# A change to a kernel

A Trainium2 kernel in raw Bass. Each change is traced through the code before it is run; then its result is given, and at the end why.

## The inputs

From the reference program:

~~~python
kernel_name = 'mk_gnn_ffn_d2_gnn_r16_4bb171'
~~~

The reference program's inputs, by name, type and shape:

~~~text
x: float32 [6250, 256]
src: int32 [100000]
dst: int32 [100000]
edge_attr_4: float32 [100000, 4]
edge_weight: float32 [100000]
L0_gnn_W1: float32 [256, 512]
L0_gnn_b1: float32 [512]
L0_gnn_W2: float32 [512, 256]
L0_gnn_b2: float32 [256]
L0_ffn_router_w: float32 [8, 256]
L0_ffn_w1: float32 [8, 256, 256]
L0_ffn_b1: float32 [8, 256]
L0_ffn_w2: float32 [8, 256, 256]
L0_ffn_b2: float32 [8, 256]
L1_gnn_mlp_w: float32 [5, 512, 256]
L1_gnn_mlp_b: float32 [5, 256]
L1_gnn_ew1: float32 [5, 1, 128]
L1_gnn_ew2: float32 [5, 3, 128]
L1_gnn_bn_g: float32 [5, 256]
L1_gnn_bn_b: float32 [5, 256]
L1_ffn_W_gat: float32 [256, 16]
L1_ffn_att_src: float32 [4, 4]
L1_ffn_att_dst: float32 [4, 4]
L1_ffn_b_gat: float32 [16]
L1_ffn_ln_gamma: float32 [16]
L1_ffn_ln_beta: float32 [16]
L1_ffn_W1: float32 [4, 256, 512]
L1_ffn_b1: float32 [4, 512]
L1_ffn_W2: float32 [4, 512, 256]
L1_ffn_b2: float32 [4, 256]
L1_ffn_edge_index: int32 [2, 65536]
~~~

## The kernel

This version passes the check below. Parts that the changes do not touch are left out, as marked.

~~~python
from contextlib import ExitStack
import concourse.bass as bass
from concourse import mybir
F32 = mybir.dt.float32
I32 = mybir.dt.int32
BF16 = mybir.dt.bfloat16
F16 = mybir.dt.float16
F32R = mybir.dt.float32r
ALU = mybir.AluOpType
ACT = mybir.ActivationFunctionType
AX = mybir.AxisListType
ds = bass.ds
P = 128
N, D = 6250, 256
NT = -(-N // P)
NP = NT * P
FB = D // P
# ... lines 18 to 24 left out
GT = 7
NG = NT // GT
GW = GT * P
# ... lines 28 to 35 left out
HX = HEADS * XD
XB = 8
LN_EPS = 1e-5
BN_EPS = 1e-5
BIG = 1e30
START = 1
# ... lines 42 to 53 left out
RA, RC, RD = 3, 6, 2
HW_N, HG = 20, 2
# ... lines 56 to 63 left out
NQ = LQ + HQ
# ... lines 65 to 79 left out
    return sum(pairs_in(n) for n in range(l))
def chunks_before(l):
    return sum(chunks_in(n) for n in range(l))
class Chain:
    def __init__(self, eng, sem, base=0):
        self.eng, self.sem, self.n = eng, sem, base
    def __call__(self, ins, wait=True):
        self.n = self.n + 1
        ins.then_inc(self.sem, 1)
        if wait:
            self.eng.wait_ge(self.sem, START + self.n)
def hold(eng):
    eng.nop(nofuse=True)
class Shared:
    pass
class Space:
    def __init__(self, nc, ctx, sems, name):
        self.nc, self.ctx, self.sems, self.name = nc, ctx, sems, name
    def sb(self, name, shape, dt=F32):
        return self.ctx.enter_context(self.nc.sbuf_tensor(f"{self.name}_{name}", shape, dt))[:]
    def ps(self, name, shape):
        return self.ctx.enter_context(self.nc.psum_tensor(f"{self.name}_{name}", shape, F32))[:]
    def sem(self, name, dma=False, pool_dma=False):
        handle = self.nc.alloc_semaphore(f"{self.name}_{name}")
        if not pool_dma:
            self.sems.append(handle)
        if not (dma or pool_dma):
            self.nc.sync.sem_inc(handle, START)
        return handle
class Sort:
    def __init__(self, sp, sh, T, nchunks, key, rec, row, cw, one, cuts=(), keys=NT, win=None):
        parts, self.one, self.keys = P, one, keys
        self.sh, self.parts, self.T, self.nchunks = sh, parts, T, nchunks
# ... lines 113 to 118 left out
        self.by = self.win
# ... lines 120 to 125 left out
        self.after = sp.sb("after", [lanes, nchunks])
# ... lines 127 to 133 left out
        self.link, self.summed, self.turned = sp.sem("link"), sp.sem("summed"), sp.sem("turned")
# ... lines 135 to 137 left out
        sh, parts = self.sh, self.parts
        link = Chain(dve, self.link)
# ... lines 140 to 147 left out
        before, keys = link.n, self.keys
# ... lines 149 to 158 left out
        link = Chain(dve, self.link, before + keys)
# ... lines 160 to 176 left out
        sh = self.sh
# ... lines 178 to 187 left out
        sh, parts, n_t, before = self.sh, self.parts, t1 - t0, link.n
# ... lines 189 to 215 left out
        link = Chain(dve, self.link, before + keys * per)
# ... lines 217 to 228 left out
        sh, parts = self.sh, self.parts
# ... lines 230 to 234 left out
        sh = self.sh
# ... lines 236 to 248 left out
        self.by, self.srcs = sp.sb("by", [P, T]), srcs
# ... lines 250 to 264 left out
        self.total, self.before = sp.sb("total", [P, 1]), self.sums[:, self.spare + 8:self.spare + 9]
# ... lines 266 to 272 left out
        sh, row = self.sh, slice(PAIR_ROW, PAIR_ROW + 1)
# ... lines 274 to 311 left out
        sh, keys, row = self.sh, self.keys, slice(PAIR_ROW, PAIR_ROW + 1)
        ends = self.ends[:, 1:keys + 1]
        last, cut, begin = (self.marks[:, n, :] for n in range(3))
# ... lines 315 to 377 left out
        nc.tensor.matmul(self.before, self.sh.below, self.total, start=True, stop=True).then_inc(self.ranked, 1)
        super().pe(nc, pe)
    def _tables_pe(self, nc, pe):
        sh = self.sh
# ... lines 382 to 401 left out
    def __init__(self, sp, T, row, rec, table, last_lanes=P):
        self.T, self.row, self.rec, self.table, self.last_lanes = T, row, rec, table, last_lanes
        self.written = [sp.sem(f"written{h}", pool_dma=True) for h in range(RINGS)]
# ... lines 405 to 430 left out
    def __init__(self, sp, nchunks, nodes, table, width, place=True):
        self.table, self.width = table, width
        self.turns = nchunks // SU
        self.nodes = nodes
        self.rows = [sp.sb(f"rows{s}", [P, U, width]) for s in range(S)] if place else None
        self.here = [sp.sem(f"here{s}", pool_dma=True) for s in range(S)]
        self.used = sp.sem("used")
# ... lines 438 to 448 left out
    def __init__(self, sp, sh, g, edges, cw, agg, agge=None, place=True, by=None):
        self.by = by
        self.sh, self.g, self.edges, self.cw, self.agg, self.agge = sh, g, edges, cw, agg, agge
        self.hot = [sp.sb(f"hot{s}", [P, U, P]) for s in range(S)] if place else None
        self.turns = g.turns
        self.hot_ready = sp.sem("hot_ready")
        self.bank = [sp.ps(f"bank{u}", [P, 512]) for u in range(U)]
        self.added = [sp.sem(f"added{u}") for u in range(U)]
        if agge is not None:
            self.edge_added = sp.sem("edge_added")
    def dve(self, nc, dve, it0, edge_terms, more_turns=0, more=None):
        turns = self.turns
        def turn(i, last):
            for s in range(S):
                if s + 1 < S:
                    self._matrices(nc, dve, it0 + i, i, s + 1, edge_terms)
                elif not last:
                    self._matrices(nc, dve, it0 + i + 1, i + 1, 0, edge_terms)
                self._sums(nc, dve, it0 + i, i, s, edge_terms)
# ... lines 468 to 520 left out
        self.flat, self.listed = flat, listed
# ... lines 522 to 526 left out
        self.raw = sp.sb("raw", [P, SU, RC])
        self.raw_here = [sp.sem(f"raw_here{s}", dma=True) for s in range(S)]
        self.landed, self.copied, self.attr_made = sp.sem("landed"), sp.sem("copied"), sp.sem("attr_made")
# ... lines 530 to 532 left out
    def dve(self, nc, dve, l, edge_terms, after_set):
        turns = self.turns_in(l)
        self._matrices(nc, dve, l, 0, 0, edge_terms)
        for i in range(turns):
            for s in range(S):
                if s + 1 < S:
                    self._matrices(nc, dve, l, i, s + 1, edge_terms)
                elif i + 1 < turns:
                    self._matrices(nc, dve, l, i + 1, 0, edge_terms)
                self._sums(nc, dve, pairs_before(l) // SU + i, i, s, edge_terms)
                after_set(i, s)
# ... lines 544 to 561 left out
        it = pairs_before(l) // SU + i
# ... lines 563 to 631 left out
        self.sh, self.table = sh, table
# ... lines 633 to 642 left out
        self.stored = [sp.sem(f"stored{j}", dma=True) for j in range(2)]
# ... lines 644 to 695 left out
    def sp(self, nc, sp):
        for w in range(HK):
            at = w // NT * GCODES
            sp.wait_ge(self.taken, START + w + 1)
            hold(sp)
            sp.dma_start(self.table[w % NT, :, at:at + GCODES], self.kept[w % 2]).then_inc(self.stored[w % 2], 16)
        for j in range(2):
            sp.wait_ge(self.stored[j], len(range(j, HK, 2)) * 16)
class Dense:
    SPAN = 2
    GROUPS = -(-NT // SPAN)
    UNITS = GROUPS * FB
    QUARTERS, SLOTS, RING = 4, 3, 4
    PER = HW_N // QUARTERS
    LOADS = GROUPS * QUARTERS
    OWN_LAST = (NP // HW - 1) * 5 // 4
    LOAD, SPLIT, BLOCKS, FIRST, LAG = OWN_LAST + 3, OWN_LAST + 8, OWN_LAST + 14, OWN_LAST + 16, 2
    SETS = LP // U - FIRST
# ... lines 714 to 717 left out
        self.sh, self.table, self.blocks, self.bank = sh, table, blocks, banks
# ... lines 719 to 723 left out
        self.slot = [flat[:, self.TABLE + j * self.SLOT:self.TABLE + (j + 1) * self.SLOT].bitcast(F16).rearrange(
            "p (w c) -> p w c", w=self.SPAN) for j in range(self.SLOTS)]
# ... lines 726 to 729 left out
        self.here = [sp.sem(f"dense_here{j}", dma=True) for j in range(self.SLOTS)]
# ... lines 731 to 810 left out
        groups = [g for g in range(self.GROUPS) if k == min(self.ended(g) + self.LAG, self.SETS - 1)]
# ... lines 812 to 824 left out
def group_rows(table, g):
    return table[ds(g * GW, GW), :].rearrange("(t p) d -> p t d", p=P)
class Grow:
# ... lines 828 to 830 left out
        self.sh, self.tok, self.x0, self.both, self.x2 = sh, sh.agg, x0, both, x2
        self.first, self.router, self.mixture = first, router, mixture
        self.w1, self.w2 = sp.sb("w1", [P, XB, FB, self.HB2 * P]), sp.sb("w2", [P, XB * self.HB2, D])
        self.b1, self.b2 = sp.sb("b1", [P, XB * self.HB2]), sp.sb("b2", [P, XB, D])
        weights = sp.sb("weights", [P, FB * self.HB1 * P + self.HB1 * D])
# ... lines 836 to 842 left out
        self.xn = spare(P, GT, D)
        self.c1, self.c2 = spare(P, self.HB1), spare(P, D)
        self.head = spare(P, FB, XB)
        self.logits, self.share = spare(P, NT, XB), spare(P, NT, XB)
        self.stats, self.mv = [spare(P, GT, 6) for _ in range(2)], [spare(P, GT, 2) for _ in range(2)]
        self.rstd = [spare(P, GT) for _ in range(2)]
        self.pre = [sp.ps(f"pre{j}", [P, 512])[:, 0:HW] for j in range(self.PRES)]
        banks = [sp.ps(f"y{j}", [P, 512]) for j in range(self.SLOTS2)]
        self.y, self.prod = [bank[:, 0:D] for bank in banks], banks[self.SLOTS2 - 1]
        self.turn = sp.ps("turn", [P, 512])[:, 0:D]
        self.first_here, self.head_here = sp.sem("first_here", dma=True), sp.sem("head_here", dma=True)
# ... lines 854 to 863 left out
        self.both_done, self.head_done, self.logit_kept = sp.sem("both_done"), sp.sem("head_done"), sp.sem("logit_kept")
        self.stated, self.aggred = sp.sem("stated"), sp.sem("aggred")
        self.var_done, self.root_done, self.inverted = sp.sem("var_done"), sp.sem("root_done"), sp.sem("inverted")
        self.xn_done, self.turned, self.kept = sp.sem("xn_done"), sp.sem("turned"), sp.sem("kept")
        self.link = sp.sem("link")
# ... lines 869 to 872 left out
        w1, b1, w2, b2 = self.first
# ... lines 874 to 883 left out
        w1, b1, w2, b2 = self.mixture
# ... lines 885 to 899 left out
        def load(g):
            sp.dma_start(self.acc2[g % 3], group_rows(self.both, g)).then_inc(self.base_here[g % 3], 16)
# ... lines 902 to 915 left out
        sh = self.sh
# ... lines 917 to 935 left out
        def turn(n):
            pe.wait_ge(self.xn_done, START + n + 1)
            if n:
                pe.wait_ge(self.kept, START + n)
            for f in range(FB):
                ins = nc.tensor.transpose(self.turn[:, f * P:(f + 1) * P], self.xn[:, n % GT, f * P:(f + 1) * P],
                                          sh.ident)
            ins.then_inc(self.turned, 1)
        def head(n):
            g, t = divmod(n, GT)
            pe.wait_ge(self.kept, START + n + 1)
            if t == 0 and g:
                pe.wait_ge(self.logit_kept, START + g)
            for f in range(FB):
                ins = nc.tensor.matmul(self.prod[:, t * 64:t * 64 + XB], self.tok[:, f, n * P:(n + 1) * P],
                                       self.head[:, f, :], start=(f == 0), stop=(f == FB - 1))
            ins.then_inc(self.head_done, 1)
# ... lines 953 to 1020 left out
        done, n = (self.y1, int(work / self.COST1)) if work < first else (self.y2, int((work - first) / self.COST2))
# ... lines 1022 to 1037 left out
        def keep(n):
            act.wait_ge(self.turned, START + n + 1)
            at = n % NT * P
            nc.scalar.copy(self.tok[:, :, at:at + P],
                           self.turn.rearrange("p (f n) -> p f n", f=FB)).then_inc(self.kept, 1)
# ... lines 1043 to 1092 left out
        stats, mv, rstd = self.stats[k % 2], self.mv[k % 2], self.rstd[k % 2]
# ... lines 1094 to 1102 left out
    def _normalise(self, nc, dve, k, x):
        mv, rstd = self.mv[k % 2], self.rstd[k % 2]
# ... lines 1105 to 1178 left out
class LastFfn:
    def __init__(self, sp, sh, tok, HB, w1, b1, w2, b2, share, base, out, parts, take):
        self.tok, self.HB, self.d, self.share, self.base, self.out = tok, HB, (w1, b1, w2, b2), share, base, out
# ... lines 1182 to 1184 left out
        self.w1, self.w2 = sp.sb("w1", [P, FB, HB * P]), sp.sb("w2", [P, HB, D])
        self.b1, self.b2 = sp.sb("b1", [P, HB]), sp.sb("b2", [P, D])
# ... lines 1187 to 1190 left out
        self.here, self.stored = ([sp.sem(f"{n}{j}", dma=True) for j in range(2)] for n in ("here", "stored"))
        self.pre_done, self.act_done, self.y_done = sp.sem("pre_done"), sp.sem("act_done"), sp.sem("y_done")
        self.y_used, self.part_added, self.link = sp.sem("y_used"), sp.sem("part_added"), sp.sem("link")
    def sp_load(self, nc, sp):
        w1, b1, w2, b2 = self.d
# ... lines 1196 to 1199 left out
    def sp(self, nc, sp):
        rows = self.out.shape[0] - (NG - 1) * GW
        whole, rest = rows // P, rows % P
        def load(g):
            j = g % 2
            if g > 1:
                sp.wait_ge(self.stored[j], g // 2 * 16)
            sp.dma_start(self.acc[j], group_rows(self.base, g)).then_inc(self.here[j], 16)
            for old, (table, _) in zip(self.old, self.parts):
                sp.dma_start(old[j], group_rows(table, g)).then_inc(self.here[j], 16)
# ... lines 1210 to 1218 left out
        sp.dma_start(self.out[at:at + whole * P, :].rearrange("(t p) d -> p t d", p=P),
                     self.acc[j][:, 0:whole, :]).then_inc(self.stored[j], 16)
        if rest:
            sp.dma_start(self.out[at + whole * P:at + rows, :],
                         self.acc[j][0:rest, whole, :]).then_inc(self.stored[j], 16)
        for k in range(2):
            sp.wait_ge(self.stored[k], (len(range(k, NG, 2)) + (1 if rest and k == j else 0)) * 16)
    def pe(self, nc, pe):
        HB = self.HB
# ... lines 1228 to 1254 left out
    def act(self, nc, act):
        act.wait_ge(self.loaded, 4 * 16)
        for g in range(NG):
            if g > 1:
                act.wait_ge(self.y_done, START + (g - 1) * GT)
            for b in range(self.HB):
                n = g * self.HB + b
                act.wait_ge(self.pre_done, START + n + 1)
                nc.scalar.activation(self.hid[g % 2][:, b, :].rearrange("p (m n) -> p m n", m=2),
                                     self.pre[n % 2][:, :, 0:HW], ACT.Gelu,
                                     bias=self.b1[:, b:b + 1]).then_inc(self.act_done, 1)
    def dve(self, nc, dve):
        terms = len(self.parts) + 1
        dve.wait_ge(self.loaded, 4 * 16)
        for g in range(NG):
            acc = self.acc[g % 2]
            dve.wait_ge(self.here[g % 2], (g // 2 + 1) * 16 * terms)
            for n in range(terms):
                for s in range(GT):
# ... lines 1274 to 1278 left out
                    else:
                        of, weight = self.b2, self.share[:, t, :]
                    nc.vector.scalar_tensor_tensor(a, of, weight, a, ALU.mult, ALU.add).then_inc(self.part_added, 1)
            for s in range(GT):
                a, t = acc[:, s, :], g * GT + s
                dve.wait_ge(self.part_added, START + ((g + 1) * terms - 1) * GT + s + 1)
                dve.wait_ge(self.y_done, START + t + 1)
# ... lines 1286 to 1369 stand in the diff
            hold(dve)
            for t in range(GT):
# ... lines 1372 to 1449 stand in the diff
    def __init__(self, sp, sh, win, rec, out):
        self.sh, self.win, self.rec, self.place, self.out = sh, win, rec, rec[:, :, 1], out
        bf = mybir.dt.bfloat16
        self.in_win = [sp.sb(f"in_win{j}", [P, self.COLS, NT], bf) for j in range(2)]
        self.in_place = [sp.sb(f"in_place{j}", [P, self.COLS, P], bf) for j in range(2)]
        self.away_win, self.away = sp.sb("away_win", [P, self.COLS, NT], bf), sp.sb("away", [P, self.COLS, P], bf)
        self.low, self.dinv = sp.sb("low", [NT, P]), sp.sb("dinv", [NT, P])
        bank = sp.ps("bank", [P, 512])
        self.deg, self.col = bank[0:NT, 0:P], bank[:, P:P + NT]
        self.squared, self.made, self.counted = sp.sem("squared"), sp.sem("made"), sp.sem("counted")
        self.floored, self.some_done, self.root_done = sp.sem("floored"), sp.sem("some_done"), sp.sem("root_done")
        self.inverted = sp.sem("inverted")
        self.dinv_done, self.turned = sp.sem("dinv_done"), sp.sem("turned")
        self.stored = sp.sem("stored", dma=True)
    def columns(self, i):
        return min(self.COLS, E1T - i * self.COLS)
    def dve_end(self, nc, dve):
        sh = self.sh
# ... lines 1468 to 1471 left out
        dve.wait_ge(self.root_done, START + 1)
        nc.vector.reciprocal(self.dinv, self.dinv).then_inc(self.inverted, 1)
# ... lines 1474 to 1476 left out
        dve.wait_ge(self.turned, START + 1)
# ... lines 1478 to 1485 left out
    def pe_end(self, nc, pe):
        pe.wait_ge(self.dinv_done, START + 1)
        nc.tensor.transpose(self.col, self.dinv, self.sh.ident[0:NT, 0:NT]).then_inc(self.turned, 1)
# ... lines 1489 to 1498 left out
        for to, away in ((self.in_win[j], self.away_win), (self.in_place[j], self.away)):
            ins = nc.scalar.activation(to[:, 0:n, :], away[:, 0:n, :], ACT.Relu, bias=self.sh.ones[:, 0:1], scale=-1.0)
        ins.then_inc(self.made, 1)
    def act(self, nc, act):
        for i in range(self.STEPS):
            self.act_step(nc, act, i)
        act.wait_ge(self.some_done, START + 1)
        nc.scalar.activation(self.dinv, self.dinv, ACT.Sqrt).then_inc(self.root_done, 1)
    def sp(self, nc, sp):
        sp.wait_ge(self.dinv_done, START + 1)
        sp.dma_start(self.out, self.dinv).then_inc(self.stored, 16)
        sp.wait_ge(self.stored, 16)
class LayerWeights:
    def __init__(self, sp, mlp_w, mlp_b, ew1, ew2, bn_g, bn_b):
        self.d = mlp_w, mlp_b, ew1, ew2, bn_g, bn_b
        self.w = sp.sb("w", [P, 2 * FB, D])
        self.ewt, self.b = sp.sb("ewt", [P, LAYERS, FB, 4]), sp.sb("b", [P, LAYERS * FB])
        self.bn_g, self.bn_b = (sp.sb(n, [P, LAYERS * FB]) for n in ("bn_g", "bn_b"))
        self.loaded, self.ew_clear = sp.sem("loaded", dma=True), sp.sem("ew_clear")
        self.w_here = sp.sem("w_here", dma=True)
# ... lines 1519 to 1521 left out
    def dve(self, nc, dve):
        nc.vector.memset(self.ewt, 0.0).then_inc(self.ew_clear, 1)
    def sp(self, nc, sp):
        mlp_w, mlp_b, ew1, ew2, bn_g, bn_b = self.d
        self.mix(sp, 0)
        for to, src in ((self.b, mlp_b), (self.bn_g, bn_g), (self.bn_b, bn_b)):
            sp.dma_start(to, src.rearrange("l (f p) -> p (l f)", p=P),
                         allow_slow_non_contiguous=True).then_inc(self.loaded, 16)
        sp.wait_ge(self.ew_clear, START + 1)
        hold(sp)
        sp.dma_start(self.ewt[:, :, 0, 3], ew1.rearrange("l k p -> p (l k)"),
                     allow_slow_non_contiguous=True).then_inc(self.loaded, 16)
        for l in range(LAYERS):
            sp.dma_start(self.ewt[:, l, 1, 0:3], ew2[l].rearrange("k p -> p k"),
                         allow_slow_non_contiguous=True).then_inc(self.loaded, 16)
class Layers:
# ... lines 1538 to 1542 left out
    def __init__(self, sp, sh, scat, edges, pairs, table, blocks, given):
        self.sh, self.scat, self.given, self.table = sh, scat, given, table
# ... lines 1545 to 1555 left out
        self.stats, self.mv = sp.sb("stats", [P, FB, self.TILES, 6]), sp.sb("mv", [P, FB, 2])
# ... lines 1557 to 1595 left out
    def act(self, nc, act):
# ... lines 1597 to 1606 left out
        def normalise(l):
            act.wait_ge(self.bn_ready, START + l)
            for m in range(self.TILES):
                for f in range(FB):
                    here = sh.h[:, f, m * HW:(m + 1) * HW]
                    ins = nc.scalar.activation(here, here, ACT.Relu, bias=sh.shift[:, f:f + 1],
                                               scale=sh.scale[:, f:f + 1])
# ... lines 1614 to 1805 left out
class Shares:
    def __init__(self, sp, v, E, all_first, share, tiles=None):
        self.v, self.E, self.all_first, self.share = v, E, all_first, share
        if tiles is None:
            tiles = [sp.sb(n, [P, NT, E]) for n in ("rank", "cmp", "ex")] + [sp.sb(n, [P, NT]) for n in ("most", "total")]
        self.rank, self.cmp, self.ex, self.most, self.total = tiles
        self.low_done, self.ex_done = sp.sem("gate_low"), sp.sem("gate_ex")
    def dve(self, nc, dve, link):
        E = self.E
# ... lines 1815 to 1828 left out
    def act(self, nc, act):
        act.wait_ge(self.low_done, START + 1)
        nc.scalar.activation(self.ex, self.ex, ACT.Exp).then_inc(self.ex_done, 1)
class Tail:
    EARLY, ALL = 2, 3
    HB = 4
    SETS = NC2 // U
# ... lines 1836 to 1990 left out
        def turn(g, last):
            for j in range(self.PER):
                if not (last and j + 1 == self.PER):
                    arrived(g, j + 1)
                experts(g, self.pieces(j))
                if not last or j + 2 < self.PER:
                    lift(g, j + 2)
# ... lines 1998 to 2300 left out
    def __init__(self, sp, sh, table):
        self.sh, self.table = sh, table
        self.x = [sp.sb(f"x{j}", [P, D]) for j in range(2)]
        self.turn = sp.ps("turn", [P, 512])[:, 0:D]
        self.here = [sp.sem(f"here{j}", dma=True) for j in range(2)]
        self.turned, self.added = sp.sem("turned"), sp.sem("added")
    def sp(self, nc, sp):
        def load(t, j, n):
            sp.wait_ge(self.turned, START + t - 1) if n is None else sp.wait_ge(self.turned, START)
            hold(sp)
            sp.dma_start(self.x[j], self.table[ds(t * P, P), :]).then_inc(self.here[j], 16)
# ... lines 2312 to 2326 left out
    def dve(self, nc, dve, t):
        dve.wait_ge(self.turned, START + t + 1)
        hold(dve)
        to = self.sh.agg[:, :, ds(t * P, P)]
        nc.vector.tensor_tensor(to, to, self.turn.rearrange("p (f n) -> p f n", f=FB), ALU.add).then_inc(self.added, 1)
class Spread:
# ... lines 2333 to 2389 left out
    def dve(self, nc, dve):
# ... lines 2391 to 2406 left out
        group = self.group
# ... lines 2408 to 2420 left out
def program(nc, x, src, dst, edge_attr_4, edge_weight, L0_gnn_W1, L0_gnn_b1, L0_gnn_W2, L0_gnn_b2, L0_ffn_router_w,
            L0_ffn_w1, L0_ffn_b1, L0_ffn_w2, L0_ffn_b2, L1_gnn_mlp_w, L1_gnn_mlp_b, L1_gnn_ew1, L1_gnn_ew2,
            L1_gnn_bn_g, L1_gnn_bn_b, L1_ffn_W_gat, L1_ffn_att_src, L1_ffn_att_dst, L1_ffn_b_gat, L1_ffn_ln_gamma,
            L1_ffn_ln_beta, L1_ffn_W1, L1_ffn_b1, L1_ffn_W2, L1_ffn_b2, L1_ffn_edge_index, out, last_phase=99):
    table = lambda name, shape: nc.dram_tensor(name, shape, F32, kind="Internal").ap()
    x0, xn0, both1, x2, x3 = (table(n, [NP, D]) for n in ("x0", "xn0", "both1", "x2", "x3"))
# ... lines 2427 to 2430 left out
    blocks = nc.dram_tensor("blocks", [NT, P, HCODES], F16, kind="Internal").ap()
    parts_y = [table(f"part_y{e}", [NP, D]) for e in range(Tail.ALL)]
    lanes = lambda lst: lst.rearrange("(p c) w -> p (c w)", p=P)
    with ExitStack() as whole:
# ... lines 2435 to 2484 left out
        def setup(space):
# ... lines 2486 to 2492 left out
            stored, listA_here = sp_.sem("stored", dma=True), sp_.sem("listA_here", dma=True)
            const, padded, recs, ready = (sp_.sem(n) for n in ("const", "padded", "recs", "ready"))
            ended = sp_.sem("ended")
            def load(sp, to, of, done):
                whole, rest = of[0:E1W * P], of[E1W * P:E1]
                if len(of.shape) == 1:
                    sp.dma_start(to[:, 0:E1W], whole.rearrange("(p t) -> p t", p=P)).then_inc(done, 16)
                    sp.dma_start(to[0:E1R, E1W:E1T], rest.rearrange("(p t) -> p t", t=1)).then_inc(done, 16)
                else:
                    sp.dma_start(to[:, 0:E1W, :], whole.rearrange("(p t) w -> p t w", p=P)).then_inc(done, 16)
                    sp.dma_start(to[0:E1R, E1W, :], rest).then_inc(done, 16)
            with nc.Block() as block:
                @block.sync
                def _(sp):
# ... lines 2507 to 2518 left out
                    sp.dma_start(x0[0:N, :], x).then_inc(stored, 16)
                    sp.wait_ge(padded, START + 4)
                    hold(sp)
                    sp.dma_start(x0[N:NP, :], zero).then_inc(stored, 16)
                    for pad, lst in zip(pads[1:], (listC, listD)):
                        sp.dma_start(lanes(lst), pad.rearrange("p c w -> p (c w)")).then_inc(stored, 16)
                    sp.wait_ge(stored, 4 * 16)
                    sp.wait_ge(recs, START + 2)
                @block.gpsimd
                def _(pool):
# ... lines 2529 to 2540 left out
                    nc.gpsimd.memset(sh.ident, 0.0).then_inc(const, 1)
# ... lines 2542 to 2565 left out
                def _(act):
                    act.wait_ge(loaded, 8 * 16)
                    act.wait_ge(ready, START + 1)
                    nc.scalar.copy(recA.bitcast(I32)[:, :, 0], dst_sb)
                    nc.scalar.copy(recA[:, :, 2], wt_sb).then_inc(recs, 1)
                    nc.scalar.copy(recC.bitcast(I32)[:, :, 0], src_sb)
                    nc.scalar.copy(recC[:, :, 2:6], attr_sb)
                    nc.scalar.copy(recD.bitcast(I32)[:, :, 0], from_sb).then_inc(recs, 1)
# ... lines 2574 to 2577 left out
                    dve.wait_ge(src_here, 2 * 16)
                    dve.wait_ge(ready, START + 1)
                    sort.dve(nc, dve)
                @block.tensor
                def _(pe):
# ... lines 2583 to 2589 stand in the diff
                one = bank[:, 0:1]
                sortC = PackedSort(space("sortC"), sh, E1T, dst_sb, recC, rowC, one, rows, src_sb, winC)
                sortD = Sort(space("sortD"), sh, E2T, NC2, to_sb, recD, rowD, cwD, one)
                with nc.Block() as block:
                    @block.sync
                    def _(sp):
                        norm.sp(nc, sp)
                    @block.scalar
                    def _(act):
                        norm.act(nc, act)
# ... lines 2600 to 2604 left out
                    def _(dve):
                        nc.vector.memset(one, 1.0).then_inc(numbers_made, 1)
                        norm.dve(nc, dve)
# ... lines 2608 to 2614 left out
        def first_sums(space):
# ... lines 2616 to 2621 left out
            here, zeroed = sp_.sem("here", dma=True), sp_.sem("zeroed")
            with nc.Block() as block:
# ... lines 2624 to 2639 left out
                def _(dve):
# ... lines 2641 to 2644 left out
                    def add_own(t):
                        dve.wait_ge(a.added[U - 1], START + (t + 1) * S)
                        add.dve(nc, dve, t)
                        dve.wait_ge(add.added, START + t + 1)
# ... lines 2649 to 2651 left out
                def _(pe):
                    nc.tensor.sem_inc(g.used, AHEAD)
                    def turn(i):
                        for s in range(S):
                            a.pe_set(nc, pe, i, s)
# ... lines 2657 to 2669 left out
        def dense(space, ffn, pool_part=None, ones=None):
            with nc.Block() as block:
# ... lines 2672 to 2682 left out
                def _(dve):
                    if ones is not None:
                        tile, done = ones
# ... lines 2686 to 2693 left out
        def grow_rows(space):
# ... lines 2695 to 2698 left out
            listed = cut(sh.h)(P, NQ, RC)
# ... lines 2700 to 2719 left out
        def messages(space):
# ... lines 2721 to 2727 left out
            with ExitStack() as part:
                space2 = lambda n: Space(nc, part, sp_.sems, "msg_" + n)
                take = cut(sh.agg)
                listed = take(P, NQ, RC)
# ... lines 2732 to 2796 left out
        def last_mixture(space):
            sp_ = space("gat")
            share = sp_.sb("share", [P, NT, XD])
            with ExitStack() as part:
                space2 = lambda n: Space(nc, part, sp_.sems, "gat_" + n)
                q = space2("in")
                h16, edges = q.sb("h16", [P, NT, HX]), q.sb("edges", [P, NC2, RD])
# ... lines 2804 to 2825 stand in the diff
                                         lanes(listD)).then_inc(edges_here, 16)
                            sp.wait_ge(edges_here, 16)
                        @block.gpsimd
                        def _(pool):
                            scatD.pool(nc, pool, GROW_D + SPREAD_D + BUILD_D + FIRST_D + sum(PER_D), E2T)
                            scatD.pool_done(pool)
                            nc.gpsimd.sem_inc(listed, 1)
                        @block.scalar
                        def _(act):
# ... lines 2835 to 2841 stand in the diff
                            norm.dve(nc, dve)
                tail = Tail(space2("att"), sh, h16, nodesD, edges, cwD, share,
                            [L1_ffn_att_src.rearrange("h x -> (h x)"), L1_ffn_att_dst.rearrange("h x -> (h x)"),
                             L1_ffn_b_gat, L1_ffn_ln_gamma, L1_ffn_ln_beta], (w1, w2, b1, b2), parts_y,
# ... lines 2846 to 2862 left out
            ffn = LastFfn(space("ffn"), sh, sh.h, 4, L1_ffn_W1[Tail.ALL], L1_ffn_b1[Tail.ALL], L1_ffn_W2[Tail.ALL],
                          L1_ffn_b2[Tail.ALL], share[:, :, Tail.ALL:XD], x3, out,
                          [(parts_y[e], share[:, :, e:e + 1]) for e in range(Tail.ALL)], cut(sh.agg))
# ... lines 2866 to 2875 left out
def kernel(**inputs):
# ... lines 2877 to 2882 left out
    for name in _INS:
        a = _np.ascontiguousarray(inputs[name])
        arrays[f"in_{name}_dram"] = a
        args.append(nc.dram_tensor(f"in_{name}_dram", a.shape, _mybir.dt.from_np(a.dtype), kind="ExternalInput").ap())
# ... lines 2887 to 2890 left out
~~~

## The check

Each version is built for the chip and then run in the instruction-level simulator with its race detector on. The run must end, and the outputs must be finite and agree with the reference within bounds. A version can fail by a data race, a semaphore race, a deadlock, NaN or inf, wrong values, a read of memory that it has not written, or a refusal by the build. The simulator fills memory that was never written with NaN and refuses most reads of bytes that still belong to an earlier tile.

## Change 1, to the kernel above

~~~diff
--- before.py
+++ after.py
@@ -1286,84 +1286,114 @@
                 nc.vector.scalar_tensor_tensor(a, self.y[t % 4][:, 0:D], self.share[:, t, :], a, ALU.mult,
                                                ALU.add).then_inc(self.y_used, 1)
 class Norm:
-    def __init__(self, sp, sh, src, normed=None, both=None, tok=None, head=None, head_out=None, add=None,
-                 summed=None, depth=2):
-        self.sh, self.src, self.normed, self.both, self.tok = sh, src, normed, both, tok
-        self.head, self.head_out, self.add, self.summed = head, head_out, add, summed
-        self.depth = depth
-        self.x, self.xn = [sp.sb(f"x{j}", [P, GT, D]) for j in range(depth)], sp.sb("xn", [P, GT, D])
-        self.sum = sp.sb("sum", [P, GT, D]) if both is not None else None
+    def __init__(self, sp, src, normed):
+        self.src, self.normed = src, normed
+        self.x, self.xn = sp.sb("x", [P, GT, D]), sp.sb("xn", [P, GT, D])
         self.stats, self.mv, self.rstd = sp.sb("stats", [P, GT, 6]), sp.sb("mv", [P, GT, 2]), sp.sb("rstd", [P, GT])
-        if tok is not None:
-            self.turn = [sp.ps(f"turn{j}", [P, 512]) for j in range(4)]
-        self.here = [sp.sem(f"here{j}", dma=True) for j in range(depth)]
-        self.link, self.stored = sp.sem("link"), sp.sem("stored")
-        self.var_done, self.root_done = sp.sem("var_done"), sp.sem("root_done")
-        self.turned, self.xn_done, self.out_done = sp.sem("turned"), sp.sem("xn_done"), sp.sem("out_done")
-        self.stores = (normed is not None) + (both is not None) + (summed is not None)
-        if tok is not None:
-            self.slot = sp.sb("slot", [P, GT, D])
-            self.copied = [sp.sem(f"copied{j}") for j in range(2)]
-            self.slotted = sp.sem("slotted")
-        if head is not None:
-            self.M = head_out.shape[2]
-            self.prod = sp.ps("prod", [P, 512])
-            self.head_done, self.head_used = sp.sem("head_done"), sp.sem("head_used")
-        if add is not None:
-            self.raw = sp.sb("raw", [P, FB, GW])
-            self.applied = sp.sem("applied")
-            self.added = [sp.sem(f"added{j}") for j in range(2)]
-            self.add_turned = sp.sem("add_turned")
-    def groups(self, eng, group):
-        for i in range(0, NG // 2):
-            for j in range(2):
-                group(i * 2 + j, j, i, False)
-        group(NG - 1, 0, NG // 2, True)
+        self.here, self.stored = sp.sem("here", dma=True), sp.sem("stored")
+        self.link, self.var_done, self.root_done = sp.sem("link"), sp.sem("var_done"), sp.sem("root_done")
+        self.xn_done = sp.sem("xn_done")
     def sp(self, nc, sp):
-        def load(g, j):
-            sp.dma_start(self.x[j % self.depth], group_rows(self.src, g)).then_inc(self.here[j % self.depth], 16)
-        def load_next(g, j):
-            done = g + (2 - self.depth)
-            sp.wait_ge(self.stored, START + done * (16 * self.stores))
+        for g in range(NG):
+            if g:
+                sp.wait_ge(self.xn_done, START + g * GT)
+                hold(sp)
+            sp.dma_start(self.x, group_rows(self.src, g)).then_inc(self.here, 16)
+            sp.wait_ge(self.xn_done, START + (g + 1) * GT)
             hold(sp)
-            sp.wait_ge(self.out_done, START + done)
-            hold(sp)
-            load(g + 1, j + 1)
-        def store(g, j):
-            if self.summed is not None:
-                sp.wait_ge(self.added[0], START + (g + 1) * 4)
-                hold(sp)
-                sp.wait_ge(self.added[1], START + (g + 1) * 3)
-                hold(sp)
-                sp.dma_start(group_rows(self.summed, g), self.x[j % self.depth]).then_inc(self.stored, 16)
-            sp.wait_ge(self.out_done, START + g + 1)
-            hold(sp)
-            if self.normed is not None:
-                sp.dma_start(group_rows(self.normed, g), self.xn).then_inc(self.stored, 16)
-            if self.both is not None:
-                sp.dma_start(group_rows(self.both, g), self.sum).then_inc(self.stored, 16)
-        def group(g, j, i, last):
-            if self.depth == 2 and not last:
-                load_next(g, j)
-            store(g, j)
-            if self.depth == 1 and not last:
-                load_next(g, j)
-        load(0, 0)
-        self.groups(sp, group)
-        sp.wait_ge(self.stored, START + NG * 16 * self.stores)
+            sp.dma_start(group_rows(self.normed, g), self.xn).then_inc(self.stored, 16)
+        sp.wait_ge(self.stored, START + NG * 16)
     PER = 3
     def dve(self, nc, dve):
-        def group(g, j, i, last):
-            x = self.x[j % self.depth]
+        for g in range(NG):
             link = Chain(dve, self.link, g * self.PER)
-            dve.wait_ge(self.here[j % self.depth], (i if self.depth == 2 else g) * 16 + 16)
-            if self.add is not None:
-                for t in range(GT):
-                    dve.wait_ge(self.add_turned, START + g * GT + t + 1)
-                    nc.vector.tensor_tensor(x[:, t, :], x[:, t, :], self.turn[t % 2][:, 0:D],
-                                            ALU.add).then_inc(self.added[t % 2], 1)
-                dve.wait_ge(self.added[0], START + (g + 1) * 4)
-                dve.wait_ge(self.added[1], START + (g + 1) * 3)
+            dve.wait_ge(self.here, (g + 1) * 16)
+            for t in range(GT):
+                ins = nc.vector.bn_stats(self.stats[:, t, :], self.x[:, t, :])
+            link(ins)
+            hold(dve)
+            for t in range(GT):
+                ins = nc.vector.bn_aggr(self.mv[:, t, :], self.stats[:, t, :])
+            link(ins)
+            nc.vector.tensor_scalar(self.rstd, self.mv[:, :, 1], LN_EPS, None, ALU.add).then_inc(self.var_done, 1)
+            dve.wait_ge(self.root_done, START + g + 1)
+            link(nc.vector.reciprocal(self.rstd, self.rstd))
+            dve.wait_ge(self.stored, START + g * 16)
+            for t in range(GT):
+                nc.vector.tensor_scalar(self.xn[:, t, :], self.x[:, t, :], self.mv[:, t, 0:1], self.rstd[:, t:t + 1],
+                                        ALU.subtract, ALU.mult).then_inc(self.xn_done, 1)
+    def act(self, nc, act):
+        for g in range(NG):
+            act.wait_ge(self.var_done, START + g + 1)
+            nc.scalar.activation(self.rstd, self.rstd, ACT.Sqrt).then_inc(self.root_done, 1)
+class LastNorm:
+    DEPTH = 3
+    def __init__(self, sp, sh, src, tok, head, head_out, summed, weights):
+        self.sh, self.src, self.tok, self.head, self.head_out = sh, src, tok, head, head_out
+        self.summed, self.weights = summed, weights
+        self.x, self.xn = [sp.sb(f"x{j}", [P, GT, D]) for j in range(self.DEPTH)], sp.sb("xn", [P, GT, D])
+        self.raw = sp.sb("raw", [P, FB, GW])
+        self.stats, self.mv, self.rstd = sp.sb("stats", [P, GT, 6]), sp.sb("mv", [P, GT, 2]), sp.sb("rstd", [P, GT])
+        self.turn = [sp.ps(f"turn{j}", [P, 512]) for j in range(4)]
+        self.prod, self.M = sp.ps("prod", [P, 512]), head_out.shape[2]
+        self.here = [sp.sem(f"here{j}", dma=True) for j in range(self.DEPTH)]
+        self.head_here, self.weights_here = sp.sem("head_here", dma=True), sp.sem("weights_here", dma=True)
+        self.link, self.stored = sp.sem("link"), sp.sem("stored", dma=True)
+        self.var_done, self.root_done = sp.sem("var_done"), sp.sem("root_done")
+        self.turned, self.xn_done = sp.sem("turned"), sp.sem("xn_done")
+        self.copied = [sp.sem(f"copied{j}") for j in range(2)]
+        self.head_done, self.head_used = sp.sem("head_done"), sp.sem("head_used")
+        self.applied, self.add_turned = sp.sem("applied"), sp.sem("add_turned")
+        self.added = [sp.sem(f"added{j}") for j in range(2)]
+    def summed_up(self, eng, g):
+        eng.wait_ge(self.added[0], START + (g + 1) * 4)
+        hold(eng)
+        eng.wait_ge(self.added[1], START + (g + 1) * 3)
+        hold(eng)
+    def sp(self, nc, sp, head_from):
+        def load(g):
+            j = g % self.DEPTH
+            sp.dma_start(self.x[j], group_rows(self.src, g)).then_inc(self.here[j], 16)
+        def store(g):
+            self.summed_up(sp, g)
+            sp.dma_start(group_rows(self.summed, g), self.x[g % self.DEPTH]).then_inc(self.stored, 16)
+        load(0)
+        sp.dma_start(self.head, head_from).then_inc(self.head_here, 16)
+        for g in range(1, self.DEPTH):
+            load(g)
+        store(0)
+        for g in range(NG):
+            for to, src in self.weights[g:g + 1] if g + 1 < NG else self.weights[g:]:
+                sp.dma_start(to, src, allow_slow_non_contiguous=True).then_inc(self.weights_here, 16)
+            if g + 1 < NG:
+                store(g + 1)
+            if g + self.DEPTH < NG:
+                sp.wait_ge(self.xn_done, START + (g + 1) * GT)
+                hold(sp)
+                sp.wait_ge(self.stored, (g + 1) * 16)
+                hold(sp)
+                load(g + self.DEPTH)
+        sp.wait_ge(self.stored, NG * 16)
+        sp.wait_ge(self.weights_here, len(self.weights) * 16)
+    PER = 3
+    def dve(self, nc, dve):
+        def add(g):
+            x = self.x[g % self.DEPTH]
+            dve.wait_ge(self.here[g % self.DEPTH], (g // self.DEPTH + 1) * 16)
+            for t in range(GT):
+                dve.wait_ge(self.add_turned, START + g * GT + t + 1)
+                nc.vector.tensor_tensor(x[:, t, :], x[:, t, :], self.turn[t % 2][:, 0:D],
+                                        ALU.add).then_inc(self.added[t % 2], 1)
+        def keep_head(g):
+            dve.wait_ge(self.head_done, START + (g + 1) * GT)
+            nc.vector.tensor_copy(self.head_out[:, ds(g * GT, GT), :],
+                                  self.prod[:, 0:GT * 64].rearrange("p (t m) -> p t m", t=GT)[:, :, 0:self.M]
+                                  ).then_inc(self.head_used, 1)
+        add(0)
+        for g in range(NG):
+            x = self.x[g % self.DEPTH]
+            link = Chain(dve, self.link, g * self.PER)
+            self.summed_up(dve, g)
             for t in range(GT):
                 ins = nc.vector.bn_stats(self.stats[:, t, :], x[:, t, :])
             link(ins)
@@ -1372,78 +1402,78 @@
                 ins = nc.vector.bn_aggr(self.mv[:, t, :], self.stats[:, t, :])
             link(ins)
             nc.vector.tensor_scalar(self.rstd, self.mv[:, :, 1], LN_EPS, None, ALU.add).then_inc(self.var_done, 1)
+            if g + 1 < NG:
+                add(g + 1)
+            if g:
+                keep_head(g - 1)
             dve.wait_ge(self.root_done, START + g + 1)
             link(nc.vector.reciprocal(self.rstd, self.rstd))
-            if self.normed is not None or self.both is not None:
-                dve.wait_ge(self.stored, START + g * (16 * self.stores))
-            if self.tok is not None:
-                dve.wait_ge(self.turned, START + g * GT)
+            dve.wait_ge(self.turned, START + g * GT)
             for t in range(GT):
-                ins = nc.vector.tensor_scalar(self.xn[:, t, :], x[:, t, :], self.mv[:, t, 0:1],
-                                              self.rstd[:, t:t + 1], ALU.subtract, ALU.mult)
-                ins.then_inc(self.xn_done, 1)
-            dve.wait_ge(self.xn_done, START + (g + 1) * GT)
-            if self.both is not None:
-                nc.vector.tensor_tensor(self.sum, x, self.xn, ALU.add).then_inc(self.out_done, 1)
-            else:
-                nc.vector.sem_inc(self.out_done, 1)
-            if self.head is not None:
-                dve.wait_ge(self.head_done, START + (g + 1) * GT)
-                nc.vector.tensor_copy(self.head_out[:, ds(g * GT, GT), :],
-                                      self.prod[:, 0:GT * 64].rearrange("p (t m) -> p t m", t=GT)[:, :, 0:self.M]
-                                      ).then_inc(self.head_used, 1)
-        self.groups(dve, group)
+                nc.vector.tensor_scalar(self.xn[:, t, :], x[:, t, :], self.mv[:, t, 0:1], self.rstd[:, t:t + 1],
+                                        ALU.subtract, ALU.mult).then_inc(self.xn_done, 1)
+        keep_head(NG - 1)
     def pe(self, nc, pe):
-        if self.add is None and self.tok is None:
-            return
-        for g in range(0, NG):
-            if self.add is not None:
-                pe.wait_ge(self.applied, START + g + 1)
-                for t in range(GT):
-                    j = t % 2
-                    pe.wait_ge(self.added[j], START + g * (4 - j) + t // 2)
-                    for f in range(FB):
-                        ins = nc.tensor.transpose(self.turn[j][:, f * P:(f + 1) * P],
-                                                  self.raw[:, f, t * P:(t + 1) * P], self.sh.ident)
-                    ins.then_inc(self.add_turned, 1)
-            def head(t):
-                pe.wait_ge(self.slotted, START + g * GT + t + 1)
-                if t == 0:
-                    pe.wait_ge(self.head_used, START + g)
-                for f in range(FB):
-                    ins = nc.tensor.matmul(self.prod[:, t * 64:t * 64 + self.M], self.slot[:, t, f * P:(f + 1) * P],
-                                           self.head[:, f, :], start=(f == 0), stop=(f == FB - 1))
-                ins.then_inc(self.head_done, 1)
+        def add(g):
+            pe.wait_ge(self.applied, START + g + 1)
             for t in range(GT):
                 j = t % 2
-                pe.wait_ge(self.xn_done, START + g * GT + t + 1)
-                pe.wait_ge(self.copied[j], START + g * (4 - j) + t // 2)
+                pe.wait_ge(self.added[j], START + g * (4 - j) + t // 2)
                 for f in range(FB):
-                    ins = nc.tensor.transpose(self.turn[2 + j][:, f * P:(f + 1) * P],
-                                              self.xn[:, t, f * P:(f + 1) * P], self.sh.ident)
-                ins.then_inc(self.turned, 1)
-                if self.head is not None and t:
-                    head(t - 1)
-            if self.head is not None:
-                head(GT - 1)
+                    ins = nc.tensor.transpose(self.turn[j][:, f * P:(f + 1) * P],
+                                              self.raw[:, f, t * P:(t + 1) * P], self.sh.ident)
+                ins.then_inc(self.add_turned, 1)
+        def turn(g, t):
+            j = t % 2
+            pe.wait_ge(self.xn_done, START + g * GT + t + 1)
+            pe.wait_ge(self.copied[j], START + g * (4 - j) + t // 2)
+            for f in range(FB):
+                ins = nc.tensor.transpose(self.turn[2 + j][:, f * P:(f + 1) * P],
+                                          self.xn[:, t, f * P:(f + 1) * P], self.sh.ident)
+            ins.then_inc(self.turned, 1)
+        def head(g, t):
+            if t == 0:
+                pe.wait_ge(self.head_used, START + g)
+            pe.wait_ge(self.copied[t % 2], START + g * (4 - t % 2) + t // 2 + 1)
+            for f in range(FB):
+                ins = nc.tensor.matmul(self.prod[:, t * 64:t * 64 + self.M],
+                                       self.tok[:, f, (g * GT + t) * P:(g * GT + t + 1) * P], self.head[:, f, :],
+                                       start=(f == 0), stop=(f == FB - 1))
+            ins.then_inc(self.head_done, 1)
+        add(0)
+        pe.wait_ge(self.head_here, 16)
+        for g in range(NG):
+            if g + 1 < NG:
+                add(g + 1)
+            for t in range(GT):
+                turn(g, t)
+                if t:
+                    head(g, t - 1)
+            head(g, GT - 1)
     def act(self, nc, act):
-        for g in range(0, NG):
-            if self.add is not None:
+        def apply(g, f):
+            if f == 0:
                 act.wait_ge(self.add_turned, START + g * GT)
-                for f in range(FB):
-                    ins = nc.scalar.activation(self.raw[:, f, :], self.add[:, f, ds(g * GW, GW)], ACT.Identity,
-                                               bias=self.sh.shift[:, f:f + 1], scale=self.sh.scale[:, f:f + 1])
+            ins = nc.scalar.activation(self.raw[:, f, :], self.tok[:, f, ds(g * GW, GW)], ACT.Identity,
+                                       bias=self.sh.shift[:, f:f + 1], scale=self.sh.scale[:, f:f + 1])
+            if f == FB - 1:
                 ins.then_inc(self.applied, 1)
+        def keep(g, t):
+            j = t % 2
+            act.wait_ge(self.turned, START + g * GT + t + 1)
+            nc.scalar.copy(self.tok[:, :, ds((g * GT + t) * P, P)],
+                           self.turn[2 + j][:, 0:D].rearrange("p (f n) -> p f n", f=FB)).then_inc(self.copied[j], 1)
+        for f in range(FB):
+            apply(0, f)
+        for f in range(FB):
+            apply(1, f)
+        for g in range(NG):
             act.wait_ge(self.var_done, START + g + 1)
             nc.scalar.activation(self.rstd, self.rstd, ACT.Sqrt).then_inc(self.root_done, 1)
-            for t in range(GT if self.tok is not None else 0):
-                j = t % 2
-                act.wait_ge(self.turned, START + g * GT + t + 1)
-                if self.head is not None:
-                    act.wait_ge(self.head_done, START + g * GT)
-                    nc.scalar.copy(self.slot[:, t, :], self.turn[2 + j][:, 0:D]).then_inc(self.slotted, 1)
-                nc.scalar.copy(self.tok[:, :, ds((g * GT + t) * P, P)],
-                               self.turn[2 + j][:, 0:D].rearrange("p (f n) -> p f n", f=FB)).then_inc(self.copied[j], 1)
+            for t in range(GT):
+                if g + 2 < NG and t in (0, 3):
+                    apply(g + 2, t // 3)
+                keep(g, t)
 class Degree:
     COLS = 16
     STEPS = -(-E1T // COLS)
@@ -2583,7 +2613,7 @@
                     pe.wait_ge(ready, START + 1)
                     sort.pe(nc, pe)
         def place_first(space):
-            norm = Norm(space("norm"), sh, x0, normed=xn0, depth=1)
+            norm = Norm(space("norm"), x0, xn0)
             with ExitStack() as psum:
                 numbers = space("numbers")
                 bank, numbers_made = numbers.ps("bank", [P, 512]), numbers.sem("made")
@@ -2804,22 +2834,20 @@
                 w1 = [q.sb(f"w1_{e}", [P, FB, Tail.HB * P]) for e in range(Tail.ALL)]
                 w2 = [q.sb(f"w2_{e}", [P, Tail.HB, D]) for e in range(Tail.ALL)]
                 b1, b2 = q.sb("b1", [P, Tail.ALL * Tail.HB]), q.sb("b2", [3, Tail.ALL, D])
-                here, edges_here, listed = q.sem("here", dma=True), q.sem("edges_here", dma=True), q.sem("listed")
+                edges_here, listed = q.sem("edges_here", dma=True), q.sem("listed")
                 with ExitStack() as part1:
                     space3 = lambda n: Space(nc, part1, sp_.sems, "gat_" + n)
                     head = space3("head").sb("w", [P, FB, HX])
-                    norm = Norm(space3("norm"), sh, x2, tok=sh.h, head=head, head_out=h16, add=sh.h, summed=x3)
+                    weights = [(b1, L1_ffn_b1[0:Tail.ALL].rearrange("e (b p) -> p (e b)", p=P)),
+                               (b2, L1_ffn_b2[0:Tail.ALL].partition_broadcast(3))]
+                    for e in range(Tail.ALL):
+                        weights.append((w1[e], L1_ffn_W1[e].rearrange("(f p) h -> p f h", p=P)))
+                        weights.append((w2[e], L1_ffn_W2[e].rearrange("(b p) d -> p b d", p=P)))
+                    norm = LastNorm(space3("norm"), sh, x2, sh.h, head, h16, x3, weights)
                     with nc.Block() as block:
                         @block.sync
                         def _(sp):
-                            sp.dma_start(head, L1_ffn_W_gat.rearrange("(f p) m -> p f m", p=P)).then_inc(here, 16)
-                            sp.dma_start(b1, L1_ffn_b1[0:Tail.ALL].rearrange("e (b p) -> p (e b)", p=P),
-                                         allow_slow_non_contiguous=True).then_inc(here, 16)
-                            sp.dma_start(b2, L1_ffn_b2[0:Tail.ALL].partition_broadcast(3)).then_inc(here, 16)
-                            for e in range(Tail.ALL):
-                                sp.dma_start(w1[e], L1_ffn_W1[e].rearrange("(f p) h -> p f h", p=P)).then_inc(here, 16)
-                                sp.dma_start(w2[e], L1_ffn_W2[e].rearrange("(b p) d -> p b d", p=P)).then_inc(here, 16)
-                            norm.sp(nc, sp)
+                            norm.sp(nc, sp, L1_ffn_W_gat.rearrange("(f p) m -> p f m", p=P))
                             sp.wait_ge(listed, START + 1)
                             hold(sp)
                             sp.dma_start(edges.rearrange("p c w -> p (c w)"),
@@ -2835,7 +2863,6 @@
                             norm.act(nc, act)
                         @block.tensor
                         def _(pe):
-                            pe.wait_ge(here, (3 + 2 * Tail.ALL) * 16)
                             norm.pe(nc, pe)
                         @block.vector
                         def _(dve):
~~~

### Trace

1. Hunks in order.
   - Old `Norm` is cut down: one `x`, one `xn`, `here`, `stored`, `xn_done`. `out_done`, `sum` and the optional paths go.
   - New `LastNorm` has three `x` slots, `raw`, `xn`, four `turn` banks, a `prod` bank, `here{0..2}`, one `stored` (dma, so no START), `head_here`, `weights_here`, `copied{0,1}` and `added{0,1}`. `slot` and `slotted` go.
   - In its `dve`, `add(g+1)` and `keep_head(g-1)` move between the variance and the root.
   - In its `pe`, the head matmuls read `tok` instead of `slot`.
   - In its `act`, `apply` runs two groups ahead.
   - `place_first` builds `Norm(space("norm"), x0, xn0)`.
   - `last_mixture` hands the weight loads to `norm.sp`. PE's wait on `here` for all nine loads goes.

2. `Norm`, with NT = 49, GT = 7, NG = 7. Does reloading the single `x` hit its readers?
   - Load 1 waits `xn_done` >= START+7. Those increments come from the last DVE reads of `x`.
   - `bn_stats` reads precede them in the DVE FIFO, and `link` waits on them.
   - The store of `xn` waits START+7(g+1), which covers all seven writes.
   - DVE rewrites `xn` only after `stored` >= START+16g. At that point exactly g stores have been issued, so the count can only mean that all have landed.
   - At g=6 the end wait is START+112 for seven stores. `here` has at most one load outstanding per wait. This class closes.

3. Removed waits in `Norm.dve`. The old `wait_ge(self.xn_done, ...)` after the normalisation is gone. The next group's `dve.wait_ge(self.here, (g + 1) * 16)` is downstream of the same `xn_done` through SP, so `x` stays ordered. `rstd` goes DVE, `var_done`, ACT, `root_done`, DVE, each with its wait.

4. `raw` in `LastNorm`. Could ACT overwrite it while PE transposes?
   - `apply(0, ·)` waits START. `apply(1, 0)` waits `add_turned` >= START+7, which is all of PE's `add(0)`.
   - In trip 0, `apply(2, 0)` waits START+14, which is `add(1)`. `apply(2, 1)` at t=3 follows on the same engine, and `applied` is incremented only there.
   - The last is `apply(6, ·)` in trip 4, since g+2 < 7, giving seven increments in all. PE's last `add(6)` asks for START+7.
   - `keep` writes group g of `tok`, while `apply` reads group g+2, whose columns are still raw. The group g read happened earlier on ACT, and its result had to pass PE and DVE before `keep(g, 0)`.

5. Deadlock across the four engines in trip 0.
   - DVE runs `add(0)`, statistics, `var_done`, `add(1)`, then waits for the root.
   - PE runs `add(0)`, the head wait, then `add(1)`, which needs `applied` START+2. ACT issues that before its first `var_done` wait.
   - ACT's wait for START+14 is met by PE's `add(1)`, which needs only DVE's `add(1)`. PE's `turn(0, 0)` then needs `xn_done` 1, from DVE after the root. All proceed.
   - Trip 3: DVE `add(4)` needs PE `add(4)`, after PE's `head(2, 6)`, which needs ACT `keep(2, 6)`. `keep_head(2)` then waits START+21, already issued. PE `head(3, 0)` waits `head_used` START+3, which that copy supplies.
   - Last trip: no `add`, then `keep_head(5)`, normalisation, `keep_head(6)` at START+49. No cycle appears.

6. PSUM banks.
   - `turn[0..1]`: PE waits `added[j]` >= START+g(4-j)+t//2. At g=1, t=1 that is START+3, the three odd adds of group 0.
   - `turn[2..3]`: the same arithmetic on `copied`.
   - `prod`: PE writes group g only after DVE's copy number g, and DVE reads only after all seven `head_done`.
   - No bank is shared by two engines at once.

7. New read of `tok` by `head`. It waits `copied[t % 2]` >= START+g(4-t%2)+t//2+1. At g=0, t=6 that is START+4, the fourth even copy. At g=6, t=6 it is START+28. This counts the very copy that wrote those columns.

8. `xn` and `x` on DVE. `turned` >= START+7g precedes rewriting `xn`. `summed_up(dve, g)` waits START+4(g+1) and START+3(g+1), and only DVE increments `added`, so the statistics read finished sums.

9. Loads. `here[g % 3]` is waited at (g//3+1)*16. Load 3 into slot 0 is issued only after `xn_done` START+7, hence after DVE's wait for load 0, so each `here` has one load in flight.
   - Weights: eight entries. Trips 0 to 5 take one each and trip 6 takes two. The only wait is for the total of 128. `head_here` has one DMA, and PE waits 16.

10. `stored`: what may be in flight when SP tests it? SP's order is `load(0)`, head, `load(1)`, `load(2)`, `store(0)`, then trip 0:
    - one weight DMA;
    - `store(g + 1)`, that is `store(1)`, reading `x[1]`, `.then_inc(self.stored, 16)`;
    - wait `xn_done` START+7;
    - `sp.wait_ge(self.stored, (g + 1) * 16)`, that is 16;
    - `load(3)` into `x[0]`.

    Both `store(0)` and `store(1)` have been issued, so the attainable total is 32 while the wait asks for 16. Nothing between the two stores waits for the first to complete.

11. Does something else prove `store(0)` finished? `summed_up(sp, 1)` waits for DVE adds, and `xn_done` counts DVE reads. Neither depends on a store. Issue order on SP does not help: the Trainium skill's DMA page says completion is not FIFO per issuing engine, and that two DMAs in flight on one semaphore can let a wait for the earlier count pass on the later one's engine completions. It asks for one semaphore per in-flight slot. Eight increments of store 0 plus eight of store 1 make 16 while half of `x[0]` is still being read.

12. Later trips. Trip 1: three stores issued, wait 32. Trip 3: five issued, wait 64, then `load(6)`. Each of the four such waits has one extra store outstanding. The final 112 matches all seven. The removed code with depth 2 ran `load_next` before `store`, so it waited for every store issued so far. The new order loses that. `LastFfn` splits `stored` by slot, whereas here one semaphore serves three slots.

13. Space. `x` gains one slot of 7*256*4 = 7168 bytes and `slot` of the same size goes. PSUM keeps five banks. Nothing grows materially.

14. Weighing. Compute ordering, counts and banks close. The open fault is the shared `stored`: its wait for (g+1)*16 can be met by increments of store g or of store g+1. It is structural, present from trip 0 on any schedule. Its consequence would be `load(3)` overwriting `x[0]` under `store(0)`, a data race behind the ambiguous wait. The forecast is a semaphore race on `stored`, with a small chance that the checker orders same-queue DMAs and lets it through.

Verdict before the run: it fails with a semaphore race (chance of passing: 14 in 100).

### Result

The version failed with a semaphore race.

~~~text
SemaphoreRace: SP (I-199280) waits for semaphore $161 gat_norm_stored >= 16, which can be met by SP (I-199270) (incremented it to 16) and also by SP (I-199276) (incremented it to 32): on hardware the wait may pass after either.
~~~

## Trying a fix

Step 10 names it: I-199270 is `store(0)`, I-199276 is `store(1)`, and both feed `gat_norm_stored` before I-199280 waits for 16. One repair is one count per `x` slot, since `load(g + self.DEPTH)` needs only its own slot's store complete.

~~~diff
--- before.py
+++ after.py
@@ -1339,5 +1339,6 @@
         self.here = [sp.sem(f"here{j}", dma=True) for j in range(self.DEPTH)]
         self.head_here, self.weights_here = sp.sem("head_here", dma=True), sp.sem("weights_here", dma=True)
-        self.link, self.stored = sp.sem("link"), sp.sem("stored", dma=True)
+        self.link = sp.sem("link")
+        self.stored = [sp.sem(f"stored{j}", dma=True) for j in range(self.DEPTH)]
         self.var_done, self.root_done = sp.sem("var_done"), sp.sem("root_done")
         self.turned, self.xn_done = sp.sem("turned"), sp.sem("xn_done")
@@ -1357,5 +1358,6 @@
         def store(g):
             self.summed_up(sp, g)
-            sp.dma_start(group_rows(self.summed, g), self.x[g % self.DEPTH]).then_inc(self.stored, 16)
+            j = g % self.DEPTH
+            sp.dma_start(group_rows(self.summed, g), self.x[j]).then_inc(self.stored[j], 16)
         load(0)
         sp.dma_start(self.head, head_from).then_inc(self.head_here, 16)
@@ -1371,8 +1373,9 @@
                 sp.wait_ge(self.xn_done, START + (g + 1) * GT)
                 hold(sp)
-                sp.wait_ge(self.stored, (g + 1) * 16)
+                sp.wait_ge(self.stored[g % self.DEPTH], (g // self.DEPTH + 1) * 16)
                 hold(sp)
                 load(g + self.DEPTH)
-        sp.wait_ge(self.stored, NG * 16)
+        for j in range(self.DEPTH):
+            sp.wait_ge(self.stored[j], len(range(j, NG, self.DEPTH)) * 16)
         sp.wait_ge(self.weights_here, len(self.weights) * 16)
     PER = 3
~~~

Store g + 3 is issued only after the wait for store g on the same slot, so each `stored` count has one attainable source. The waits ask for 16, 16, 16 and 32, and the end waits for 48, 32 and 32, seven stores in all. The patch needs two more semaphores. A second fault may still lie behind the first, most likely in the order of DVE's reads and rewrites, but the other counts recount cleanly. Chance of passing: 85 in 100.

The patched version passed the check.

The run confirms that per-slot counts satisfy the check; the patched version was not run on a chip. It cures the fault: the wait before each reload now counts only stores of its own slot, and the next store of that slot is issued after it. It gives up nothing of the change: three slots and the order of stores and loads stay, at the price of two semaphores. No other printed line needs the same mending.

## Why change 1 failed

An increment that a wait does not count is safe when it is ordered after that wait or after the increments it counts. The later store's increments are ordered after neither: a DMA's packets may be spread over engines, and nothing is ordered across them. Before the change, issuing each store after the wait gave that order.

On hardware (not run) the wait can pass while `store(0)` still reads `x[0]`. Within one ring the write of `load(3)` still comes after the read of `store(0)`. Where the packets of the two DMAs for the same bytes run on different engines, nothing orders them, and `load(3)` can overwrite rows bound for `x3`. The overwriting in step 14 depends on that condition, which the step does not state.

The trace in hindsight. Steps 10 and 11 decided it and hold: more than one store is issued, and no other wait proves the earlier one complete. Step 12 recounts correctly for trips 0 to 3 and the end. The result settles the doubt left in step 14: the checker does not take the shared queue as an order between the two stores. The patched version leaves the lines of steps 2 to 8 unchanged, and its pass supports them in the check. No deciding step rested on left-out lines.

To carry over. When a store is moved ahead of the wait that frees a slot, count the DMAs already issued on that semaphore at the wait. If the attainable total exceeds the awaited value, as with 32 against 16 here, and nothing orders the extra increments after the wait or after the counted ones, the wait does not prove that the earlier store has finished.
